# A change to a kernel

A Trainium2 kernel in raw Bass. Each change is traced through the code before it is run; then its result is given, and at the end why.

## The inputs

From the reference program:

~~~python
kernel_name = 'mk_seq_preln_d1_jaxref_r4_71c0b6'
~~~

The reference program's inputs, by name, type and shape:

~~~text
L0_attn_X: float32 [8, 512, 256]
L0_attn_Wq: float32 [256, 1024]
L0_attn_Wk: float32 [256, 256]
L0_attn_Wv: float32 [256, 256]
L0_attn_Wo: float32 [1024, 256]
L0_ffn_ln1_g: float32 [256]
L0_ffn_ln1_b: float32 [256]
L0_ffn_w1: float32 [1024, 256]
L0_ffn_b1: float32 [1024]
L0_ffn_ln2_g: float32 [1024]
L0_ffn_ln2_b: float32 [1024]
L0_ffn_w2: float32 [256, 1024]
L0_ffn_b2: float32 [256]
~~~

## The kernel

This version passes the check below. Parts that the changes do not touch are left out, as marked.

~~~python
from contextlib import ExitStack
import concourse.bass as bass
from concourse import mybir
P = 128
F32 = mybir.dt.float32
F32R = mybir.dt.float32r
BF16 = mybir.dt.bfloat16
ALU = mybir.AluOpType
ACT = mybir.ActivationFunctionType
AX_X = mybir.AxisListType.X
WINDOW = 64
SINK = 4
HD = 64
LN_EPS = 1e-5
MASKED = -1.0e30
TINY = 1.1754943508222875e-38
BIG = 3.0e38
def layer_kernel(nc, X, Wq, Wk, Wv, Wo, ln1_g, ln1_b, w1, b1, ln2_g, ln2_b, w2, b2, out):
    B, T, D = X.shape
    NH = Wq.shape[1] // HD
    NKV = Wk.shape[1] // HD
    REP = NH // NKV
    HID = w1.shape[0]
    NQ = T // P
    KD = D // P
    KF = HID // P
    KO = NH * HD // P
# ... lines 28 to 35 stand in the diff
    assert T % P == 0 and REP == 4 and NQ == 4 and KD == 2 and P == 2 * WINDOW
    x_tiles = X.rearrange("b (n p) d -> p (b n) d", p=P)
    out_tiles = out.rearrange("b (n p) d -> p (b n) d", p=P)
    ctx = ExitStack()
    with ctx:
        def sb(name, shape, dt=F32, scope=ctx):
            return scope.enter_context(nc.sbuf_tensor(name, shape, dt))
        def sem(name):
            return ctx.enter_context(nc.semaphore(name))
        x_all = sb("x_all", [P, B * NQ, D])
        wq_hi, wq_lo = (sb(f"wq_{s}", [P, KD, NH * HD], F32R) for s in ("hi", "lo"))
        wk_hi, wk_lo = (sb(f"wk_{s}", [P, KD, NKV * HD], F32R) for s in ("hi", "lo"))
        wv_hi, wv_lo = (sb(f"wv_{s}", [P, KD, NKV * HD], F32R) for s in ("hi", "lo"))
        wo_hi, wo_lo = (sb(f"wo_{s}", [P, KO, D], F32R) for s in ("hi", "lo"))
        t1T = sb("t1T", [P, KD, HID], F32R)
        t2T = sb("t2T", [P, KF, D], F32R)
        x_stats = sb("x_stats", [P, B * NQ, 6])
        lnb1 = sb("lnb1", [P, KD])
        lnb2 = sb("lnb2", [P, KF])
        mask_first = sb("mask_first", [P, P])
        mask_rest = sb("mask_rest", [P, KEYS])
        ident = sb("ident", [P, P])
# ... lines 58 to 67 left out
        with setup:
            st_wq = sb("st_wq", [P, KD, NH * HD], scope=setup)
            st_wk = sb("st_wk", [P, KD, NKV * HD], scope=setup)
            st_wv = sb("st_wv", [P, KD, NKV * HD], scope=setup)
            st_wo = sb("st_wo", [P, KO, D], scope=setup)
            st_w1 = sb("st_w1", [P, KF, D], scope=setup)
            st_w2 = sb("st_w2", [P, KD, HID], scope=setup)
# ... lines 75 to 82 left out
            tern = sb("tern", [P, 2, KF * D], BF16, scope=setup)
        attn = ExitStack()
        with attn:
            stats = sb("stats", [P, NQ, 6], scope=attn)
# ... lines 87 to 104 stand in the diff
        ffn = ExitStack()
        with ffn:
            bias1 = sb("bias1", [P, HID], scope=ffn)
            bias2 = sb("bias2", [P, D], scope=ffn)
# ... lines 109 to 119 left out
            fx_hi, fx_lo = (sb(f"fx_{s}", [P, 2, D], F32R, ffn) for s in ("hi", "lo"))
# ... lines 121 to 126 left out
            ht_hi, ht_lo = (sb(f"ht_{s}", [P, HID], F32R, ffn) for s in ("hi", "lo"))
        psum = ExitStack()
        with psum:
            ps_score = [psum.enter_context(nc.psum_tensor(f"ps_score{i}", [P, 512], F32)) for i in range(2)]
# ... lines 131 to 137 stand in the diff
            ps_th = [psum_ffn.enter_context(nc.psum_tensor(f"ps_th{i}", [P, 512], F32)) for i in range(2)]
            ps_tx = psum_ffn.enter_context(nc.psum_tensor("ps_tx", [P, 512], F32))
            ps_o = psum_ffn.enter_context(nc.psum_tensor("ps_o", [P, 512], F32))
        x_loaded = sem("x_loaded")
# ... lines 142 to 151 left out
        tT_ready = sem("tT_ready")
# ... lines 153 to 156 left out
        rstd_ready = sem("rstd_ready")
        xn_ready = sem("xn_ready")
        job_mm = sem("job_mm")
        job_hi = sem("job_hi")
# ... lines 161 to 176 stand in the diff
        fbias_mm = sem("fbias_mm")
        f_chain = sem("f_chain")
        f_pow_in = sem("f_pow_in")
        f_pow_out = sem("f_pow_out")
# ... lines 181 to 193 left out
        scale2_ready = sem("scale2_ready")
        th_mm = sem("th_mm")
        th_hi = sem("th_hi")
        th_free = sem("th_free")
# ... lines 198 to 208 stand in the diff
        NEXT_JOBS = sum(j[2] == 1 for j in ORDER)
        NEXT_HIS = sum(j[2] == 1 for j in HI_ORDER)
        assert JOBS % 2 == 0 and KO == 2 * NKV and NQ == NKV == 4
        PRE, FIRST, MID, LAST, DRAIN = range(5)
        ON = {-1: (MID, LAST, DRAIN), 0: (FIRST, MID, LAST), 1: (PRE, FIRST, MID)}
        def has(phase, rel):
            return phase in ON[rel]
        def at(b, per_batch, offset):
            return b[0] * per_batch + (b[1] * per_batch + offset)
        def jobs_of(phase, s):
            return [j for j in JOBS_AT.get(s, []) if has(phase, j[2])]
        def job_offset(phase, job):
            n = [j for j in ORDER if has(phase, j[2])].index(job)
            return n + (JOBS if phase == PRE else NEXT_JOBS if phase == FIRST else
                        NEXT_JOBS - 4 if phase in (MID, LAST) else -4)
        def hi_offset(phase, job):
            n = [j for j in HI_ORDER if has(phase, j[2])].index(job)
            return n + (HIS if phase == PRE else NEXT_HIS)
        def job_done(phase, b, kind, i):
            job = [j for j in ORDER if j[:2] == (kind, i)][0]
            if job[2] == 1:
                before = {FIRST: PRE, MID: MID, LAST: MID}[phase]
                return at(b, JOBS, job_offset(before, job) - JOBS + 3)
            return at(b, JOBS, job_offset(phase, job) + 3)
        PAIRS = 2 * UNITS
        HALOS = UNITS - NKV
        ALL_JOBS = B * JOBS
# ... lines 236 to 254 left out
        block = ctx.enter_context(nc.Block())
        @block.sync
        def _(sp):
            sp.dma_start(st_w1[:, :, :], w1.rearrange("(n p) d -> p n d", p=P)).then_inc(w_loaded[1], 16)
            sp.dma_start(st_w2[:, :, :], w2.rearrange("(n p) h -> p n h", p=P)).then_inc(w_loaded[2], 16)
            with nc.allow_non_contiguous_dma(reason="per-partition vectors of the layer norms"):
                sp.dma_start(lnb1[:, :], ln1_b.rearrange("(k p) -> p k", p=P)).then_inc(w_loaded[3], 16)
                sp.dma_start(lnb2[:, :], ln2_b.rearrange("(k p) -> p k", p=P)).then_inc(w_loaded[3], 16)
            with sp.Fori(0, B) as b:
                sp.wait_ge(x_loaded, b * 16 + 16)
# ... lines 265 to 279 stand in the diff
                sp.dma_start(dst[:, :], src.partition_broadcast(P)).then_inc(ffn_loaded, 16)
            with sp.Fori(0, B) as c:
                for j in range(4):
                    sp.wait_ge(o_free, c * 4 + (1 + j + 1))
                    sp.dma_start(out_tiles[:, bass.ds(c * 4 + j, 1), :], f_out[:, j:j + 1, :])\
                      .then_inc(stored[j], 16)
            for j in range(4):
                sp.wait_ge(stored[j], 16 + 16 * B)
        @block.gpsimd
        def _(pool):
            def pool_gate():
                pool.tensor_tensor(gate[:, 0:1], ones[:, 0:1], ones[:, 0:1], ALU.mult)
            n = [0]
            def link(ins):
                n[0] += 1
                ins.then_inc(pool_consts, 1)
# ... lines 296 to 298 left out
            for m in (ident, ident_bf):
# ... lines 300 to 302 left out
            for m in (mask_first, mask_rest):
# ... lines 304 to 306 left out
                lo = SINK if m is mask_first else 0
                link(pool.affine_select(out=m[:, lo:P], in_=m[:, lo:P], compare_op=ALU.is_ge, fill=MASKED,
                                        base=lo + WINDOW - 1, pattern=[[1, P - lo]], channel_multiplier=-1))
            link(pool.affine_select(out=mask_rest[:, P:P + WINDOW], in_=mask_rest[:, P:P + WINDOW],
                                    compare_op=ALU.is_ge, fill=MASKED, base=-1, pattern=[[1, WINDOW]],
# ... lines 312 to 344 stand in the diff
            pool.wait_ge(f_pow_in, 2)
            pool.tensor_tensor(f_r2[:, :], f_var2[:, :], neg_half[:, :], ALU.pow).then_inc(f_pow_out, 1)
            pool.wait_ge(f_chain, 6)
            def step(n, k):
                t = k - 1
                if active(n, t):
# ... lines 351 to 354 left out
                    pool.tensor_tensor(hid[:, t % 4, :], hid[:, t % 4, :], gain2[:, :], ALU.mult).then_inc(hn_ready, 1)
                    pool.tensor_tensor(f_xb[:, t % 4:t % 4 + 1, :], x_all[:, bass.ds(n * 4 + t, 1), :],
                                       bias2[:, :].unsqueeze(1), ALU.add).then_inc(xb_ready, 1)
            tile_loop(pool, step)
        @block.scalar
        def _(act):
            for dst, src in ((st_wq, Wq), (st_wk, Wk), (st_wv, Wv), (st_wo, Wo)):
                act.dma_start(dst[:, :, :], src.rearrange("(k p) n -> p k n", p=P)).then_inc(w_loaded[0], 16)
# ... lines 363 to 367 left out
            for hi, src in ((wq_hi, st_wq), (wk_hi, st_wk), (wv_hi, st_wv), (wo_hi, st_wo)):
                act.activation(hi[:, :, :], src[:, :, :], ACT.Copy).then_inc(hi_ready, 1)
            act.wait_ge(setup_done, 1)
            def hi_part(phase, b, job):
                kind, i, _ = job
                offset = job_offset(phase, job)
# ... lines 374 to 386 stand in the diff
                act.wait_ge(rec_ready, at(b, UNITS, u + 1))
                act.wait_ge(pt_mm, at(b, UNITS, u + 1))
                for j in range(REP):
                    last = act.activation(probs[:, u % 4, j, 0:w], scores[:, u % 2, j, 0:w], ACT.Exp,
                                          bias=neg_max[:, u % 2, j:j + 1], scale=-1.0,
                                          accum_out=row_sum[:, u % 2, j:j + 1])
                last.then_inc(exp_done, 1)
            def copy_pt(b, u):
                act.wait_ge(pt_mm, at(b, UNITS, 4 + u + 1))
                act.wait_ge(y_mm, at(b, UNITS, u + 1))
# ... lines 397 to 420 stand in the diff
            batch_ring(act, body)
            act.wait_ge(job_free, 2 + ALL_JOBS)
            def step(n, k):
                t = k - 3
                if active(n, t):
                    for h in range(2):
                        act.wait_ge(th_mm, n * 8 + (2 * t + h + 1))
                        act.activation(ht_hi[:, 512 * h:512 * h + 512], ps_th[h][:, :], ACT.Copy).then_inc(th_hi, 1)
                t = k + 1
                if active(n, t):
                    act.wait_ge(tx_mm, n * 4 + (t + 1))
                    act.activation(fx_hi[:, t % 2, :], ps_tx[:, 0:D], ACT.Copy).then_inc(tx_hi, 1)
# ... lines 433 to 440 left out
                                   bias=h_negmean[:, t % 4:t % 4 + 1]).then_inc(centred, 1)
            tile_loop(act, step)
        @block.vector
# ... lines 444 to 451 stand in the diff
            steps = [0]
            def link(ins):
                steps[0] += 1
                ins.then_inc(dve_step, 1)
# ... lines 456 to 464 left out
            dve.tensor_scalar(tot_diag[:, :], ident[0:2, 0:2], tot[:, 0:1], None, ALU.mult).then_inc(sums_ready, 1)
            dve.wait_ge(total_ready, 2)
            link(dve.tensor_scalar(wmean[:, :], ps_job[0][:, 0:2], 1.0 / (HID * D), 1e-5, ALU.mult, ALU.max))
            link(dve.reciprocal(wscale[:, :], wmean[:, :]))
            link(dve.reciprocal(winv[:, :], wscale[:, :]))
            link(dve.tensor_tensor(wscale_sq[:, :], wscale[:, :], wscale[:, :], ALU.mult))
            for i, st in enumerate((st_w1, st_w2)):
                flat = st[:, :, :].rearrange("p n d -> p (n d)")
                link(dve.tensor_scalar(pos[:, :], flat, wscale[:, i:i + 1], 0.5, ALU.mult, ALU.is_gt))
                link(dve.tensor_scalar(neg[:, :], flat, wscale[:, i:i + 1], -0.5, ALU.mult, ALU.is_lt))
                dve.tensor_tensor(tern[:, i, :], pos[:, :], neg[:, :], ALU.subtract).then_inc(tern_ready, 1)
                dve.wait_ge(tern_ready, i + 1)
            for i, (lo, hi, src) in enumerate(((wq_lo, wq_hi, st_wq), (wk_lo, wk_hi, st_wk),
                                               (wv_lo, wv_hi, st_wv), (wo_lo, wo_hi, st_wo))):
                dve.wait_ge(hi_ready, i + 1)
                dve.tensor_tensor(lo[:, :, :], src[:, :, :], hi[:, :, :].bitcast(F32), ALU.subtract)
            for i, dst in enumerate((t1T[:, 0, :], t1T[:, 1, :],
# ... lines 482 to 488 stand in the diff
                kind, i, _ = job
                offset = job_offset(phase, job)
                ps = ps_job[offset % 2]
                if job in HI_ORDER:
                    dve.wait_ge(job_hi, at(b, HIS, hi_offset(phase, job) + 1))
# ... lines 494 to 515 stand in the diff
                ins.then_inc(job_free, 1)
            def result_stats(phase, b, qb):
                dve.wait_ge(job_free, at(b, JOBS, job_offset(phase, ("O", NQ + qb, -1)) + 3))
                row = x_all[:, bass.ds(at(b, NQ, qb - NQ), 1), :].rearrange("p o d -> p (o d)")
                dve.bn_stats(x_stats[:, bass.ds(at(b, NQ, qb - NQ), 1), :].rearrange("p o s -> p (o s)"), row)
            def mask_and_max(b, u, pair):
                w = KEYS if u % NQ else P
                mask = mask_rest if u % NQ else mask_first
                if pair == 0:
                    dve.wait_ge(exp_done, at(b, UNITS, u + 1))
                dve.wait_ge(score_mm, at(b, PAIRS, 2 * u + pair + 1))
                dve_gate(1 + (2 * u + pair) % 4)
                for j in (pair, pair + 2):
                    last = dve.tensor_tensor_reduce(
                        scores[:, u % 2, j, 0:w], ps_score[pair][:, (j // 2) * 256:(j // 2) * 256 + w],
                        mask[:, 0:w], -1.0, BIG, ALU.add, ALU.min, neg_max[:, u % 2, j:j + 1])
# ... lines 532 to 555 stand in the diff
                for n in range(NQ):
                    row = x_all[:, bass.ds(at(b, NQ, NQ + n), 1), :].rearrange("p o d -> p (o d)")
                    last = dve.bn_stats(stats[:, n, :], row)
# ... lines 559 to 566 left out
            def normalise(b):
                dve.wait_ge(rstd_ready, at(b, 1, 2))
                for n in range(NQ):
                    row = x_all[:, bass.ds(at(b, NQ, NQ + n), 1), :].rearrange("p o d -> p (o d)")
                    last = dve.tensor_scalar(xn[:, n, :], row, moments[:, n, 0:1], rstd[:, n:n + 1],
                                             ALU.subtract, ALU.mult)
# ... lines 573 to 587 stand in the diff
                    for job in jobs_of(phase, s):
                        lo_part(phase, b, job)
                    if has(phase, 1) and s == LN_STEP:
                        token_stats(b)
                    if has(phase, 1) and s == XN_STEP:
                        normalise(b)
            batch_ring(dve, body)
            dve.wait_ge(job_free, 2 + ALL_JOBS)
            links = [0]
            def step_link(ins):
                links[0] += 1
                ins.then_inc(f_chain, 1)
# ... lines 600 to 606 left out
            step_link(dve.tensor_tensor(f_var2[:, :], f_moments[:, :, 1], f_r1[:, :], ALU.mult))
            step_link(dve.tensor_tensor(f_var2[:, :], f_var2[:, :], f_r1[:, :], ALU.mult))
            dve.tensor_scalar(f_var2[:, :], f_var2[:, :], LN_EPS, None, ALU.add).then_inc(f_pow_in, 1)
            dve.wait_ge(f_pow_out, 2)
            step_link(dve.tensor_tensor(scale1[:, :], f_r1[:, :], f_r2[:, :], ALU.mult))
            dve.tensor_scalar(scale1[:, :], scale1[:, :], winv[:, 0:1], None, ALU.mult)
            dve.wait_ge(ffn_loaded, 64)
            dve.wait_ge(fbias_mm, 1)
            dve.scalar_tensor_tensor(out=bias1[:, :], in0=ps_z[0][:, :], scalar=winv[:, 0:1], in1=bias1[:, :],
                                     op0=ALU.mult, op1=ALU.add)
            step_link(dve.scalar_tensor_tensor(out=bias2[:, :], in0=ps_o[:, 0:D], scalar=winv[:, 1:2],
                                               in1=bias2[:, :], op0=ALU.mult, op1=ALU.add))
            assert links[0] == 6
            def step(n, k):
# ... lines 621 to 628 left out
                if active(n, t):
                    dve.wait_ge(tx_hi, n * 4 + (t + 1))
                    dve.tensor_tensor(fx_lo[:, t % 2, :], ps_tx[:, 0:D], fx_hi[:, t % 2, :].bitcast(F32),
                                      ALU.subtract).then_inc(tx_free, 1)
# ... lines 633 to 638 left out
                if active(n, t):
                    dve.wait_ge(z_mm, n * 4 + (t + 1))
                    dve.scalar_tensor_tensor(out=hid[:, t % 4, :], in0=ps_z[t % 2][:, :],
                                             scalar=scale1[:, bass.ds(n * 4 + t, 1)], in1=bias1[:, :],
                                             op0=ALU.mult, op1=ALU.add).then_inc(z_free, 1)
                t = k - 1
                if active(n, t):
# ... lines 646 to 650 left out
                    dve.tensor_scalar(h_negmean[:, t % 4:t % 4 + 1], h_moments[:, t % 4, 0:1], -1.0, None,
                                      ALU.mult).then_inc(mean_ready, 1)
                    dve.tensor_scalar(h_var[:, t % 4:t % 4 + 1], h_moments[:, t % 4, 1:2], LN_EPS,
                                      wscale_sq[:, 1:2], ALU.add, ALU.mult).then_inc(var_done, 1)
                t = k - 3
                if active(n, t):
# ... lines 657 to 660 left out
                    dve.scalar_tensor_tensor(out=f_out[:, t % 4, :], in0=ps_o[:, 0:D],
                                             scalar=scale2[:, t % 4:t % 4 + 1], in1=f_xb[:, t % 4, :],
                                             op0=ALU.mult, op1=ALU.add).then_inc(o_free, 1)
                t = k + 2
                if active(n, t):
                    row = x_all[:, bass.ds(n * 4 + t, 1), :].rearrange("p o d -> p (o d)")
                    dve.scalar_tensor_tensor(out=f_xm[:, t % 2, :], in0=row,
                                             scalar=f_moments[:, bass.ds(n * 4 + t, 1), 0:1].rearrange("p o d -> p (o d)"),
                                             in1=gain1[:, :], op0=ALU.subtract, op1=ALU.mult).then_inc(xm_ready, 1)
            tile_loop(dve, step)
        @block.tensor
        def _(pe):
            pe.wait_ge(masks_ready, 1)
            pe.wait_ge(sums_ready, 1)
            pe.transpose(ps_job[0][0:2, 0:P], wsum[:, :], ident[:, :]).then_inc(total_ready, 1)
# ... lines 676 to 682 stand in the diff
                        src = tern[:, 0, n * D + i * P:n * D + (i + 1) * P]
                    else:
                        k, d = (i - 2) * (KF // 2) + n // 2, n % 2
                        src = tern[:, 1, d * HID + k * P:d * HID + (k + 1) * P]
                    last = pe.transpose(bank[:, n * P:(n + 1) * P], src, ident_bf[:, :])
                last.then_inc(tern_T, 1)
            pe.wait_ge(setup_done, 1)
            def split_matmul(dst, terms):
                n = len(terms)
                for i, (s_hi, s_lo, m_hi, m_lo) in enumerate(terms):
                    pe.matmul(dst, s_hi, m_hi, start=(i == 0), stop=False)
                    pe.matmul(dst, s_hi, m_lo, start=False, stop=False)
                    last = pe.matmul(dst, s_lo, m_hi, start=False, stop=(i == n - 1))
                return last
            def scores_of(phase, b, u, pair):
                g, qb = divmod(u, NQ)
                w = KEYS if qb else P
                pe.wait_ge(score_free, at(b, PAIRS, 2 * u + pair + 1))
                if pair == 0 and qb == 0:
# ... lines 702 to 719 stand in the diff
                for j in range(REP):
                    last = pe.transpose(ps_pt_own[:, j * P:(j + 1) * P], probs[:, u % 4, j, 0:P], ident[:, :])
                if u % NQ:
                    for j in range(REP):
                        last = pe.transpose(ps_pt_halo[0:HALO, j * P:(j + 1) * P], probs[:, u % 4, j, P:KEYS],
                                            ident[:, :])
                last.then_inc(pt_mm, 1)
            def outputs_of(phase, b, u):
                g, qb = divmod(u % UNITS, NQ)
# ... lines 729 to 743 stand in the diff
                ps = ps_job[offset % 2]
                pe.wait_ge(job_free, at(b, JOBS, offset + 1))
                if kind == "X":
                    pe.wait_ge(xn_ready, at(b, 1, 2))
# ... lines 748 to 775 stand in the diff
            def body(phase, b):
                for s in range(UNITS):
                    if has(phase, 0):
                        scores_of(phase, b, s, 0)
                        scores_of(phase, b, s, 1)
                    if has(phase, 0 if s >= 2 else -1):
# ... lines 782 to 787 stand in the diff
            pe.wait_ge(w_loaded[3], 32)
            pe.wait_ge(job_free, 2 + ALL_JOBS)
            for h in range(2):
                for k in range(KD):
                    pe.matmul(ps_z[0][:, 512 * h:512 * h + 512], lnb1[:, k:k + 1].to_broadcast([P, P]),
                              t1T[:, k, 512 * h:512 * h + 512].bitcast(F32), start=(k == 0), stop=(k == KD - 1))
            for k in range(KF):
                last = pe.matmul(ps_o[:, 0:D], lnb2[:, k:k + 1].to_broadcast([P, P]),
# ... lines 796 to 798 left out
            def ternary_matmul(dst, terms):
                n = len(terms)
                for i, (a_hi, a_lo, w) in enumerate(terms):
                    pe.matmul(dst, a_hi, w, start=(i == 0), stop=False)
                    last = pe.matmul(dst, a_lo, w, start=False, stop=(i == n - 1))
                return last
            def step(n, k):
                t = k - 3
                if active(n, t):
                    pe.wait_ge(hn_ready, n * 4 + (t + 1))
                    for h in range(2):
                        pe.wait_ge(th_free, n * 8 + (2 * t + h + 1))
                        for i in range(4):
                            c = 4 * h + i
                            last = pe.transpose(ps_th[h][:, i * P:(i + 1) * P], hid[:, t % 4, c * P:(c + 1) * P],
                                                ident[:, :])
                        last.then_inc(th_mm, 1)
                t = k + 1
                if active(n, t):
                    pe.wait_ge(xm_ready, n * 4 + (t + 1))
                    pe.wait_ge(tx_free, n * 4 + (t + 1))
                    for i in range(KD):
                        last = pe.transpose(ps_tx[:, i * P:(i + 1) * P], f_xm[:, t % 2, i * P:(i + 1) * P],
                                            ident[:, :])
# ... lines 823 to 859 left out
~~~

## The check

Each version is built for the chip and then run in the instruction-level simulator with its race detector on. The run must end, and the outputs must be finite and agree with the reference within bounds. A version can fail by a data race, a semaphore race, a deadlock, NaN or inf, wrong values, a read of memory that it has not written, or a refusal by the build. The simulator fills memory that was never written with NaN and refuses most reads of bytes that still belong to an earlier tile.

## Change 1, to the kernel above

~~~diff
--- before.py
+++ after.py
@@ -28,8 +28,6 @@
     KM = NKV * HD // P
     HALO = WINDOW + SINK
     KEYS = P + HALO
-    EXT = NQ * KEYS
-    HALF = EXT // 2
     UNITS = NQ * NKV
     NT = B * NQ
     SCALE = 1.0 / HD ** 0.5
@@ -87,18 +85,18 @@
             moments = sb("moments", [P, NQ, 2], scope=attn)
             var_eps = sb("var_eps", [P, NQ], scope=attn)
             rstd = sb("rstd", [P, NQ], scope=attn)
-            xt_hi, xt_lo = (sb(f"xt_{s}", [P, KD, NQ, KEYS], F32R, attn) for s in ("hi", "lo"))
-            q_hi, q_lo = (sb(f"q_{s}", [P, 2, 2, T], F32R, attn) for s in ("hi", "lo"))
-            k_hi, k_lo = (sb(f"k_{s}", [P, KM, EXT], F32R, attn) for s in ("hi", "lo"))
-            ks_hi, ks_lo = (sb(f"ks_{s}", [P, KM, EXT], F32R, attn) for s in ("hi", "lo"))
-            v_own = sb("v_own", [P, NQ, NKV, 2, HD], scope=attn)
-            v_halo = sb("v_halo", [HALO, NQ - 1, NKV, 2, HD], scope=attn)
+            xt_hi, xt_lo = (sb(f"xt_{s}", [P, KD, T], F32R, attn) for s in ("hi", "lo"))
+            qq = sb("qq", [P, 2, REP, T], F32R, attn)
+            kk_hi, kk_lo = (sb(f"kk_{s}", [P, NKV, NQ, KEYS], F32R, attn) for s in ("hi", "lo"))
+            v_own = sb("v_own", [P, NQ, NKV * HD], scope=attn)
+            v_halo = sb("v_halo", [HALO, NQ - 1, NKV * HD], scope=attn)
             scores = sb("scores", [P, 2, REP, KEYS], scope=attn)
             xn = sb("xn", [P, NQ, D], scope=attn)
             probs = sb("probs", [P, 4, REP, KEYS], scope=attn)
             neg_max = sb("neg_max", [P, 2, REP], scope=attn)
             row_sum = sb("row_sum", [P, 2, REP], scope=attn)
-            row_rec = sb("row_rec", [P, 2, REP], scope=attn)
+            row_rec = sb("row_rec", [P, 4, REP], scope=attn)
+            yn = sb("yn", [P, 2, REP * HD], scope=attn)
             pt_own = sb("pt_own", [P, 2, REP * P], scope=attn)
             pt_halo = sb("pt_halo", [HALO, 2, REP * P], scope=attn)
             y_hi, y_lo = (sb(f"y_{s}", [P, NQ, KO // 2, P], F32R, attn) for s in ("hi", "lo"))
@@ -131,7 +129,8 @@
             ps_job = [psum.enter_context(nc.psum_tensor(f"ps_job{i}", [P, 512], F32)) for i in range(2)]
             ps_pt_own = psum.enter_context(nc.psum_tensor("ps_pt_own", [P, 512], F32))
             ps_pt_halo = psum.enter_context(nc.psum_tensor("ps_pt_halo", [P, 512], F32))
-            ps_y = [psum.enter_context(nc.psum_tensor(f"ps_y{i}", [P, 512], F32)) for i in range(2)]
+            ps_y = psum.enter_context(nc.psum_tensor("ps_y", [P, 512], F32))
+            ps_yt = psum.enter_context(nc.psum_tensor("ps_yt", [P, 512], F32))
         psum_ffn = ExitStack()
         with psum_ffn:
             ps_z = [psum_ffn.enter_context(nc.psum_tensor(f"ps_z{i}", [P, 1024], F32)) for i in range(2)]
@@ -161,16 +160,18 @@
         job_free = sem("job_free")
         ext_ready = sem("ext_ready")
         k_swapped = sem("k_swapped")
+        v_moved = sem("v_moved")
         score_mm = sem("score_mm")
         score_free = sem("score_free")
         exp_done = sem("exp_done")
         rec_chain = sem("rec_chain")
         rec_ready = sem("rec_ready")
-        probs_ready = sem("probs_ready")
         pt_mm = sem("pt_mm")
         pt_own_done = sem("pt_own_done")
         pt_halo_done = sem("pt_halo_done")
         y_mm = sem("y_mm")
+        yn_ready = sem("yn_ready")
+        yt_mm = sem("yt_mm")
         y_hi_done = sem("y_hi_done")
         y_free = sem("y_free")
         ffn_loaded = sem("ffn_loaded")
@@ -198,11 +199,13 @@
         o_mm = sem("o_mm")
         o_free = sem("o_free")
         stored = [sem(f"stored{i}") for i in range(4)]
-        JOBS_AT = {0: [("V", 1, 0), ("Q", 2, 0)], 1: [("O", 4, -1), ("V", 2, 0)], 2: [("O", 5, -1), ("Q", 3, 0)],
-                   3: [("O", 6, -1), ("V", 3, 0)], 4: [("O", 7, -1), ("K", 2, 0)], 5: [("K", 3, 0), ("Q", 4, 0)],
-                   6: [("Q", 5, 0)], 7: [("Q", 6, 0)], 8: [("Q", 7, 0)], 9: [("X", 0, 1), ("X", 1, 1), ("O", 0, 0)],
-                   10: [("O", 1, 0)], 11: [("O", 2, 0), ("K", 0, 1)], 12: [("O", 3, 0), ("K", 1, 1)], 13: [("Q", 0, 1)], 14: [("Q", 1, 1)], 15: [("V", 0, 1)]}
-        LN_STEP, POW_STEP, XN_STEP, HALO_STEP = 5, 5, 7, 8
+        JOBS_AT = {0: [("V", 1, 0), ("Q", 2, 0)], 1: [("V", 2, 0), ("Q", 3, 0)], 2: [("O", 4, -1), ("V", 3, 0)],
+                   3: [("O", 5, -1)], 4: [("O", 6, -1), ("K", 1, 0)], 5: [("O", 7, -1), ("Q", 4, 0)],
+                   6: [("Q", 5, 0)], 7: [("Q", 6, 0)], 8: [("Q", 7, 0)], 9: [("X", 0, 1), ("X", 1, 1)],
+                   10: [("O", 0, 0), ("K", 0, 1)], 11: [("O", 1, 0)], 12: [("O", 2, 0), ("Q", 0, 1)],
+                   13: [("O", 3, 0), ("Q", 1, 1)], 15: [("V", 0, 1)]}
+        LN_STEP, POW_STEP, XN_STEP = 5, 6, 7
+        HALO_STEPS = {5: ("K", 1, 0), 11: ("K", 0, 1)}
         ORDER = [j for s in range(UNITS) for j in JOBS_AT.get(s, [])]
         HI_ORDER = [j for j in ORDER if j[0] in "QXK"]
         JOBS, HIS = len(ORDER), len(HI_ORDER)
@@ -265,15 +268,23 @@
                 sp.dma_start(x_all[:, bass.ds(b * NQ, NQ), :], x_tiles[:, bass.ds(b * NQ, NQ), :])\
                   .then_inc(x_loaded, 16)
             def swap_keys(count, m):
+                sp.wait_ge(ext_ready, count)
+                lower, upper = slice(0, HD), slice(HD, P)
+                for kk in (kk_hi, kk_lo):
+                    for g, src, dst in ((2 * m, lower, upper), (2 * m + 1, upper, lower)):
+                        sp.dma_start(kk[dst, g, :, :].bitcast(F32), kk[src, g, :, :].bitcast(F32))\
+                          .then_inc(k_swapped, 16)
+            def move_values(count, i):
                 sp.wait_ge(job_free, count)
-                for src, dst in ((k_hi, ks_hi), (k_lo, ks_lo)):
-                    sp.dma_start(dst[0:HD, m, :].bitcast(F32), src[HD:P, m, :].bitcast(F32)).then_inc(k_swapped, 16)
-                    sp.dma_start(dst[HD:P, m, :].bitcast(F32), src[0:HD, m, :].bitcast(F32)).then_inc(k_swapped, 16)
+                sp.dma_start(v_halo[0:WINDOW, i - 1, :], v_own[P - WINDOW:P, i - 1, :]).then_inc(v_moved, 16)
+                sp.dma_start(v_halo[WINDOW:HALO, i - 1, :], v_own[0:SINK, 0, :]).then_inc(v_moved, 16)
             def body(phase, b):
                 for s in range(UNITS):
                     for job in jobs_of(phase, s):
-                        if job[0] == "K" and job[1] % 2:
-                            swap_keys(at(b, JOBS, job_offset(phase, job) + 3), job[1] // 2)
+                        if job[0] == "K":
+                            swap_keys(at(b, KM, 2 if job[1] else 3), job[1])
+                        if job[0] == "V" and job[1]:
+                            move_values(at(b, JOBS, job_offset(phase, job) + 3), job[1])
             batch_ring(sp, body)
             sp.wait_ge(job_free, 2 + ALL_JOBS)
             for dst, src in ((bias1, b1), (bias2, b2), (gain1, ln1_g), (gain2, ln2_g)):
@@ -312,33 +323,27 @@
                                     channel_multiplier=-1))
             pool.memset(gate[:, 31:32], 0.0).then_inc(masks_ready, 1)
             pool.wait_ge(setup_done, 1)
-            for xt in (xt_hi, xt_lo):
-                for k in range(KD):
-                    pool.memset(xt[:, k, 0, P:KEYS].bitcast(F32), 0.0)
+            for kk in (kk_hi, kk_lo):
+                pool.memset(kk[:, :, 0, P:KEYS].bitcast(F32), 0.0)
             def power(b):
                 pool.wait_ge(var_ready, at(b, 1, 2))
                 pool.tensor_tensor(rstd[:, :], var_eps[:, :], neg_half[:, 0:NQ], ALU.pow).then_inc(rstd_ready, 1)
-            def halo_columns(count):
+            def halo_columns(count, m):
                 pool.wait_ge(job_free, count)
                 pool_gate()
-                for k in range(KD):
-                    for xt in (xt_hi, xt_lo):
-                        pool.tensor_copy(xt[:, k, 1:NQ, P:P + WINDOW], xt[:, k, 0:NQ - 1, WINDOW:P])
-                        last = pool.tensor_copy(xt[:, k, 1:NQ, P + WINDOW:KEYS],
-                                                xt[:, k, 0:1, 0:SINK].to_broadcast([P, NQ - 1, SINK]))
+                for g, rows in ((2 * m, slice(0, HD)), (2 * m + 1, slice(HD, P))):
+                    for kk in (kk_hi, kk_lo):
+                        pool.tensor_copy(kk[rows, g, 1:NQ, P:P + WINDOW], kk[rows, g, 0:NQ - 1, WINDOW:P])
+                        last = pool.tensor_copy(kk[rows, g, 1:NQ, P + WINDOW:KEYS],
+                                                kk[rows, g, 0:1, 0:SINK].to_broadcast([HD, NQ - 1, SINK]))
                 last.then_inc(ext_ready, 1)
             def body(phase, b):
                 for s in range(UNITS):
-                    if has(phase, 0):
-                        w = KEYS if s % NQ else P
-                        pool.wait_ge(rec_ready, at(b, UNITS, 2 + s + 1))
-                        pool.tensor_tensor(probs[:, s % 4, :, 0:w], probs[:, s % 4, :, 0:w],
-                                           row_rec[:, s % 2, :].unsqueeze(2).to_broadcast([P, REP, w]), ALU.mult)\
-                            .then_inc(probs_ready, 1)
+                    if s in HALO_STEPS and has(phase, HALO_STEPS[s][2]):
+                        job = HALO_STEPS[s]
+                        halo_columns(at(b, JOBS, job_offset(phase, job) + 3), job[1])
                     if has(phase, 1) and s == POW_STEP:
                         power(b)
-                    if has(phase, 1) and s == HALO_STEP:
-                        halo_columns(at(b, JOBS, job_offset(phase, ("X", KD - 1, 1)) + 3))
             batch_ring(pool, body)
             pool.wait_ge(f_pow_in, 1)
             pool.tensor_tensor(f_r1[:, :], f_var[:, :], neg_half[:, :], ALU.pow).then_inc(f_pow_out, 1)
@@ -374,13 +379,17 @@
                 ps = ps_job[offset % 2]
                 act.wait_ge(job_mm, at(b, JOBS, offset + 1))
                 if kind == "X":
-                    act.activation(xt_hi[:, i, :, 0:P], ps[:, :].rearrange("p (n t) -> p n t", n=NQ), ACT.Copy)\
-                       .then_inc(job_hi, 1)
-                elif kind == "K":
-                    m, h = divmod(i, 2)
-                    act.activation(k_hi[:, m, h * HALF:(h + 1) * HALF], ps[:, 0:HALF], ACT.Copy).then_inc(job_hi, 1)
-                elif kind == "Q":
-                    act.activation(q_hi[:, i // 2 % 2, i % 2, :], ps[:, :], ACT.Copy, scale=SCALE).then_inc(job_hi, 1)
+                    act.activation(xt_hi[:, i, :], ps[:, :], ACT.Copy).then_inc(job_hi, 1)
+                    return
+                for half in range(2):
+                    rows = slice(half * HD, (half + 1) * HD)
+                    if kind == "K":
+                        last = act.activation(kk_hi[rows, 2 * i + half, :, 0:P],
+                                              ps[rows, :].rearrange("p (n t) -> p n t", n=NQ), ACT.Copy)
+                    else:
+                        last = act.activation(qq[rows, i // 2 % 2, i % 2 * 2 + half, :], ps[rows, :], ACT.Copy,
+                                              scale=SCALE)
+                last.then_inc(job_hi, 1)
             def exps(b, u):
                 w = KEYS if u % NQ else P
                 act.wait_ge(score_free, at(b, PAIRS, 2 + 2 * u + 2))
@@ -397,24 +406,21 @@
                 act.activation(pt_own[:, u % 2, :], ps_pt_own[:, :], ACT.Copy).then_inc(pt_own_done, 1)
             def y_hi_part(phase, b, u):
                 g, qb = divmod(u % UNITS, NQ)
-                act.wait_ge(y_mm, at(b, UNITS, 2 + u + 1))
+                act.wait_ge(yt_mm, at(b, UNITS, 2 + u + 1))
                 if 0 <= u < NQ and has(phase, -1):
                     act.wait_ge(job_mm, at(b, JOBS, job_offset(phase, ("O", NQ + qb, -1)) + 1))
                 elif u >= 0 and g == 2:
                     act.wait_ge(job_mm, at(b, JOBS, job_offset(phase, ("O", qb, 0)) + 1))
-                for half in range(2):
-                    rows = slice(half * HD, (half + 1) * HD)
-                    src = ps_y[u % 2][rows, :].rearrange("p (m h q) -> p m h q", m=2, h=2)[:, :, half, :]
-                    last = act.activation(y_hi[rows, qb, g % 2 * 2:g % 2 * 2 + 2, :], src, ACT.Copy)
-                last.then_inc(y_hi_done, 1)
+                act.activation(y_hi[:, qb, g % 2 * 2:g % 2 * 2 + 2, :],
+                               ps_yt[:, 0:2 * P].rearrange("p (k t) -> p k t", k=2), ACT.Copy).then_inc(y_hi_done, 1)
             def body(phase, b):
                 for s in range(UNITS):
                     if has(phase, 0):
                         exps(b, s)
                     if has(phase, 0 if s >= 2 else -1):
                         copy_pt(b, s - 2)
-                    if has(phase, 0 if s >= 3 else -1):
-                        y_hi_part(phase, b, s - 3)
+                    if has(phase, 0 if s >= 4 else -1):
+                        y_hi_part(phase, b, s - 4)
                     for job in jobs_of(phase, s):
                         if job in HI_ORDER:
                             hi_part(phase, b, job)
@@ -444,8 +450,8 @@
         def _(dve):
             def dve_gate(i=0):
                 dve.memset(gate[:, 1 + i:2 + i], 0.0)
-            for i, (s, n) in enumerate(((job_free, 2), (score_free, 2), (exp_done, 2), (rec_ready, 2), (probs_ready, 2),
-                         (pt_mm, 4), (pt_own_done, 1), (pt_halo_done, 1), (y_mm, 2), (y_free, 2),
+            for i, (s, n) in enumerate(((job_free, 2), (score_free, 2), (exp_done, 2), (rec_ready, 2), (yn_ready, 4), (yt_mm, 2),
+                         (pt_mm, 4), (pt_own_done, 1), (pt_halo_done, 1), (y_mm, 2), (y_free, 1),
                          (tx_free, 1), (th_free, 2), (z_free, 2), (o_free, 1), (x_loaded, 16),
                          *((x, 16) for x in stored))):
                 dve.memset(gate[:, 8 + i:9 + i], 0.0).then_inc(s, n)
@@ -482,7 +488,7 @@
                                      t2T[:, 0:KF // 2, :].rearrange("p k d -> p (k d)"),
                                      t2T[:, KF // 2:KF, :].rearrange("p k d -> p (k d)"))):
                 dve.wait_ge(tern_T, i + 1)
-                dve.tensor_copy(dst, (ps_score + ps_y)[i][:, :].bitcast(BF16)).then_inc(tT_ready, 1)
+                dve.tensor_copy(dst, (*ps_score, ps_y, ps_yt)[i][:, :].bitcast(BF16)).then_inc(tT_ready, 1)
             dve.memset(gate[:, 7:8], 0.0).then_inc(setup_done, 1)
             dve.wait_ge(setup_done, 1)
             def lo_part(phase, b, job):
@@ -494,22 +500,21 @@
                 else:
                     dve.wait_ge(job_mm, at(b, JOBS, offset + 1))
                 if kind == "X":
-                    ins = dve.tensor_tensor(xt_lo[:, i, :, 0:P], ps[:, :].rearrange("p (n t) -> p n t", n=NQ),
-                                            xt_hi[:, i, :, 0:P].bitcast(F32), ALU.subtract)
-                elif kind == "K":
-                    m, h = divmod(i, 2)
-                    cols = slice(h * HALF, (h + 1) * HALF)
-                    ins = dve.tensor_tensor(k_lo[:, m, cols], ps[:, 0:HALF], k_hi[:, m, cols].bitcast(F32),
-                                            ALU.subtract)
-                elif kind == "Q":
-                    ins = dve.scalar_tensor_tensor(out=q_lo[:, i // 2 % 2, i % 2, :], in0=ps[:, :], scalar=SCALE,
-                                                   in1=q_hi[:, i // 2 % 2, i % 2, :].bitcast(F32), op0=ALU.mult, op1=ALU.subtract)
+                    ins = dve.tensor_tensor(xt_lo[:, i, :], ps[:, :], xt_hi[:, i, :].bitcast(F32), ALU.subtract)
+                elif kind in "KQ":
+                    for half in range(2):
+                        rows, other = slice(half * HD, (half + 1) * HD), slice((1 - half) * HD, (2 - half) * HD)
+                        if kind == "K":
+                            ins = dve.tensor_tensor(kk_lo[rows, 2 * i + half, :, 0:P],
+                                                    ps[rows, :].rearrange("p (n t) -> p n t", n=NQ),
+                                                    kk_hi[rows, 2 * i + half, :, 0:P].bitcast(F32), ALU.subtract)
+                        else:
+                            slot, j = i // 2 % 2, i % 2 * 2 + half
+                            ins = dve.scalar_tensor_tensor(out=qq[other, slot, j, :], in0=ps[rows, :], scalar=SCALE,
+                                                           in1=qq[rows, slot, j, :].bitcast(F32),
+                                                           op0=ALU.mult, op1=ALU.subtract)
                 elif kind == "V":
-                    own = ps[:, 0:NKV * HD].rearrange("p (g o d) -> p g o d", g=NKV, o=1)
-                    ins = dve.tensor_copy(v_own[:, i, :, :, :], own.to_broadcast([P, NKV, 2, HD]))
-                    if i:
-                        halo = ps[0:HALO, 256:256 + NKV * HD].rearrange("p (g o d) -> p g o d", g=NKV, o=1)
-                        ins = dve.tensor_copy(v_halo[:, i - 1, :, :, :], halo.to_broadcast([HALO, NKV, 2, HD]))
+                    ins = dve.tensor_copy(v_own[:, i, :], ps[:, 0:NKV * HD])
                 else:
                     row = x_all[:, bass.ds(at(b, NQ, i if i < NQ else i - 2 * NQ), 1), :].rearrange("p o d -> p (o d)")
                     ins = dve.tensor_tensor(row, row, ps[:, 0:D], ALU.add)
@@ -532,24 +537,29 @@
                 last.then_inc(score_free, 1)
             def reciprocals(b, u):
                 dve.wait_ge(exp_done, at(b, UNITS, 2 + u + 1))
-                dve.wait_ge(probs_ready, at(b, UNITS, u + 1))
-                dve.tensor_scalar(row_rec[:, u % 2, :], row_sum[:, u % 2, :], TINY, None, ALU.max)\
+                dve.wait_ge(yn_ready, at(b, UNITS, u + 1))
+                dve.tensor_scalar(row_rec[:, u % 4, :], row_sum[:, u % 2, :], TINY, None, ALU.max)\
                     .then_inc(rec_chain, 1)
                 dve.wait_ge(rec_chain, at(b, UNITS, u + 1))
-                dve.reciprocal(row_rec[:, u % 2, :], row_rec[:, u % 2, :]).then_inc(rec_ready, 1)
+                dve.reciprocal(row_rec[:, u % 4, :], row_rec[:, u % 4, :]).then_inc(rec_ready, 1)
             def copy_pt(b, u):
                 dve.wait_ge(pt_mm, at(b, UNITS, 4 + u + 1))
                 dve.wait_ge(y_mm, at(b, UNITS, u + 1))
                 dve.tensor_copy(pt_halo[:, u % 2, :], ps_pt_halo[0:HALO, :]).then_inc(pt_halo_done, 1)
+            def normalise_outputs(b, u):
+                dve.wait_ge(y_mm, at(b, UNITS, 2 + u + 1))
+                dve.wait_ge(rec_ready, at(b, UNITS, 2 + u + 1))
+                dve.wait_ge(yt_mm, at(b, UNITS, u + 1))
+                dve.tensor_tensor(yn[:, u % 2, :].rearrange("p (j d) -> p j d", j=REP),
+                                   ps_y[:, 0:REP * HD].rearrange("p (j d) -> p j d", j=REP),
+                                   row_rec[:, u % 4, :].unsqueeze(2).to_broadcast([P, REP, HD]), ALU.mult)\
+                    .then_inc(yn_ready, 1)
             def y_lo_part(b, u):
                 g, qb = divmod(u % UNITS, NQ)
                 dve.wait_ge(y_hi_done, at(b, UNITS, u + 1))
-                for half in range(2):
-                    rows = slice(half * HD, (half + 1) * HD)
-                    src = ps_y[u % 2][rows, :].rearrange("p (m h q) -> p m h q", m=2, h=2)[:, :, half, :]
-                    last = dve.tensor_tensor(y_lo[rows, qb, g % 2 * 2:g % 2 * 2 + 2, :], src,
-                                             y_hi[rows, qb, g % 2 * 2:g % 2 * 2 + 2, :].bitcast(F32), ALU.subtract)
-                last.then_inc(y_free, 1)
+                dve.tensor_tensor(y_lo[:, qb, g % 2 * 2:g % 2 * 2 + 2, :],
+                                  ps_yt[:, 0:2 * P].rearrange("p (k t) -> p k t", k=2),
+                                  y_hi[:, qb, g % 2 * 2:g % 2 * 2 + 2, :].bitcast(F32), ALU.subtract).then_inc(y_free, 1)
             CHAIN = 2
             def token_stats(b):
                 dve.wait_ge(x_loaded, at(b, 16, 48))
@@ -573,15 +583,17 @@
                 last.then_inc(xn_ready, 1)
             def body(phase, b):
                 for s in range(UNITS):
+                    if has(phase, 0 if s >= 4 else -1):
+                        normalise_outputs(b, s - 4)
                     if has(phase, 0 if s >= 1 else -1):
                         reciprocals(b, s - 1)
                     if has(phase, 0):
                         mask_and_max(b, s, 0)
                         mask_and_max(b, s, 1)
+                    if has(phase, 0 if s >= 5 else -1):
+                        y_lo_part(b, s - 5)
                     if (s - 2) % NQ and has(phase, 0 if s >= 2 else -1):
                         copy_pt(b, s - 2)
-                    if has(phase, 0 if s >= 4 else -1):
-                        y_lo_part(b, s - 4)
                     for kind, i, _ in jobs_of(phase, s - 1):
                         if kind == "O" and i >= NQ:
                             result_stats(phase, b, i - NQ)
@@ -676,7 +688,7 @@
             pe.wait_ge(sums_ready, 2)
             pe.matmul(ps_job[0][:, 0:2], ones[0:2, :], tot_diag[:, :], start=True, stop=True).then_inc(total_ready, 1)
             for i in range(4):
-                bank = (ps_score + ps_y)[i][:, :].bitcast(BF16)
+                bank = (*ps_score, ps_y, ps_yt)[i][:, :].bitcast(BF16)
                 pe.wait_ge(tern_ready, i // 2 + 1)
                 for n in range(KF):
                     if i < 2:
@@ -702,18 +714,14 @@
                     pe.wait_ge(job_free, job_done(phase, b, "Q", 2 * g + 1))
                     if g % 2 == 0:
                         pe.wait_ge(k_swapped, at(b, 64 * KM, 64 * (g // 2 + 1)))
-                half = pair
                 for j in (pair, pair + 2):
-                    rows = slice(half * HD, (half + 1) * HD)
-                    kh, kl = (k_hi, k_lo) if g % 2 == half else (ks_hi, ks_lo)
-                    last = split_matmul(ps_score[pair][:, (j // 2) * 256:(j // 2) * 256 + w],
-                                        [(q_hi[rows, g % 2, j // 2, qb * P:(qb + 1) * P],
-                                          q_lo[rows, g % 2, j // 2, qb * P:(qb + 1) * P],
-                                          kh[rows, g // 2, qb * KEYS:qb * KEYS + w],
-                                          kl[rows, g // 2, qb * KEYS:qb * KEYS + w])])
+                    dst = ps_score[pair][:, (j // 2) * 256:(j // 2) * 256 + w]
+                    q = qq[:, g % 2, j, qb * P:(qb + 1) * P]
+                    pe.matmul(dst, q, kk_hi[:, g, qb, 0:w], start=True, stop=False)
+                    last = pe.matmul(dst, q, kk_lo[:, g, qb, 0:w], start=False, stop=True)
                 last.then_inc(score_mm, 1)
             def transpose_probs(b, u):
-                pe.wait_ge(probs_ready, at(b, UNITS, 2 + u + 1))
+                pe.wait_ge(exp_done, at(b, UNITS, 2 + u + 1))
                 pe.wait_ge(pt_own_done, at(b, UNITS, u + 1))
                 if u % NQ:
                     pe.wait_ge(pt_halo_done, at(b, HALOS, halos_before(u) + 1))
@@ -729,15 +737,25 @@
                 pe.wait_ge(pt_own_done, at(b, UNITS, 1 + u + 1))
                 if qb:
                     pe.wait_ge(pt_halo_done, at(b, HALOS, 1 + halos_before(u) + 1))
-                pe.wait_ge(y_free, at(b, UNITS, u + 1))
+                pe.wait_ge(yn_ready, at(b, UNITS, 4 + u))
                 if 0 <= u < NQ:
                     pe.wait_ge(job_free, job_done(phase, b, "V", qb))
-                v = v_own[:, qb, g, :, :].rearrange("p t d -> p (t d)")
-                last = pe.matmul(ps_y[u % 2][:, :], v, pt_own[:, u % 2, :], start=True, stop=(qb == 0))
-                if qb:
-                    v = v_halo[:, qb - 1, g, :, :].rearrange("p t d -> p (t d)")
-                    last = pe.matmul(ps_y[u % 2][:, :], v, pt_halo[:, u % 2, :], start=False, stop=True)
+                    if qb:
+                        pe.wait_ge(v_moved, at(b, 32 * (NQ - 1), 32 * qb))
+                for j in range(REP):
+                    dst, cols = ps_y[:, j * HD:(j + 1) * HD], slice(g * HD, (g + 1) * HD)
+                    last = pe.matmul(dst, pt_own[:, u % 2, j * P:(j + 1) * P], v_own[:, qb, cols],
+                                     start=True, stop=(qb == 0))
+                    if qb:
+                        last = pe.matmul(dst, pt_halo[:, u % 2, j * P:(j + 1) * P], v_halo[:, qb - 1, cols],
+                                         start=False, stop=True)
                 last.then_inc(y_mm, 1)
+            def transpose_outputs(b, u):
+                pe.wait_ge(yn_ready, at(b, UNITS, 4 + u + 1))
+                pe.wait_ge(y_free, at(b, UNITS, u + 1))
+                for k in range(2):
+                    last = pe.transpose(ps_yt[:, k * P:(k + 1) * P], yn[:, u % 2, k * P:(k + 1) * P], ident[:, :])
+                last.then_inc(yt_mm, 1)
             def job_product(phase, b, job):
                 kind, i, _ = job
                 offset = job_offset(phase, job)
@@ -748,28 +766,20 @@
                     for n in range(NQ):
                         last = pe.transpose(ps[:, n * P:(n + 1) * P], xn[:, n, i * P:(i + 1) * P], ident[:, :])
                 elif kind == "K":
-                    if i == 0:
-                        pe.wait_ge(ext_ready, at(b, 1, 2))
-                    m, h = divmod(i, 2)
-                    cols = slice(h * (NQ // 2), (h + 1) * (NQ // 2))
-                    last = split_matmul(ps[:, 0:HALF],
-                                        [(wk_hi[:, k, m * P:(m + 1) * P], wk_lo[:, k, m * P:(m + 1) * P],
-                                          xt_hi[:, k, cols, :], xt_lo[:, k, cols, :]) for k in range(KD)])
+                    last = split_matmul(ps[:, :],
+                                        [(wk_hi[:, k, i * P:(i + 1) * P], wk_lo[:, k, i * P:(i + 1) * P],
+                                          xt_hi[:, k, :], xt_lo[:, k, :]) for k in range(KD)])
                 elif kind == "V":
                     last = split_matmul(ps[:, 0:256],
-                                        [(xt_hi[:, k, i, 0:P], xt_lo[:, k, i, 0:P], wv_hi[:, k, :], wv_lo[:, k, :])
-                                         for k in range(KD)])
-                    if i:
-                        last = split_matmul(ps[0:HALO, 256:512],
-                                            [(xt_hi[:, k, i, P:KEYS], xt_lo[:, k, i, P:KEYS],
-                                              wv_hi[:, k, :], wv_lo[:, k, :]) for k in range(KD)])
+                                        [(xt_hi[:, k, i * P:(i + 1) * P], xt_lo[:, k, i * P:(i + 1) * P],
+                                          wv_hi[:, k, :], wv_lo[:, k, :]) for k in range(KD)])
                 elif kind == "Q":
                     last = split_matmul(ps[:, :],
                                         [(wq_hi[:, k, i * P:(i + 1) * P], wq_lo[:, k, i * P:(i + 1) * P],
-                                          xt_hi[:, k, :, 0:P], xt_lo[:, k, :, 0:P]) for k in range(KD)])
+                                          xt_hi[:, k, :], xt_lo[:, k, :]) for k in range(KD)])
                 else:
                     half, qb = divmod(i, NQ)
-                    pe.wait_ge(y_free, at(b, UNITS, 2 + (qb - NQ if half else qb + NQ) + 1))
+                    pe.wait_ge(y_free, at(b, UNITS, 1 + (qb - NQ if half else qb + NQ) + 1))
                     last = split_matmul(ps[:, 0:D], [(y_hi[:, qb, k, :], y_lo[:, qb, k, :], wo_hi[:, half * KO // 2 + k, :],
                                                       wo_lo[:, half * KO // 2 + k, :]) for k in range(KO // 2)])
                 last.then_inc(job_mm, 1)
@@ -782,6 +792,8 @@
                         transpose_probs(b, s - 2)
                     if has(phase, 0 if s >= 3 else -1):
                         outputs_of(phase, b, s - 3)
+                    if has(phase, 0 if s >= 4 else -1):
+                        transpose_outputs(b, s - 4)
                     for job in jobs_of(phase, s):
                         job_product(phase, b, job)
             batch_ring(pe, body)
~~~

### Trace

1. The diff, in order.
 - Constants: EXT and HALF go.
 - SBUF: xt becomes [P,KD,T]. qq [P,2,REP,T] replaces q_hi/q_lo. kk_hi/kk_lo [P,NKV,NQ,KEYS] replace k and ks. v_own and v_halo lose the doubling. row_rec gets 4 slots; yn is new.
 - PSUM: ps_y becomes one bank, ps_yt is new.
 - Semaphores: v_moved, yn_ready, yt_mm are added; probs_ready goes.
 - JOBS_AT, POW_STEP 6 and HALO_STEPS are new.
 - sync: swap_keys waits ext_ready; move_values is new.
 - gpsimd: memset of kk, halo_columns per m; the probability scaling goes.
 - scalar: hi_part by halves, y_hi from ps_yt at s-4.
 - vector: presets, lo_part, reciprocals, normalise_outputs, y_lo at s-5.
 - tensor: two-matmul scores, outputs with P as stationary operand, transpose_outputs.

2. Space. Bytes per partition, old against new: xt 2·2·4·196·4=12544 to 2·2·512·4=8192. q 2·4·512·4=16384; qq 2·4·512·4=16384. k and ks 4·2·784·4=25088; kk 2·4·784·4=25088. v_own 8192 to 4096; v_halo 6144 to 3072. yn adds 2048 and row_rec 32. The sum shrinks. PSUM: 2+2+2+1+1=8 banks, as before.

3. Does the score algebra hold? Act writes `qq[rows, slot, i%2*2+half]` = hi on rows of half. Vector writes lo into `qq[other, ...]`. Head j has hi in half j%2 and lo in the other. The score is q^T·kk with kk holding k_g in both halves: (hi+lo)·(k_hi+k_lo). kk_hi rows 0:64 for even g are written by act, then copied by DMA to the upper half; odd g the other way. `(2*m, lower, upper), (2*m+1, upper, lower)` matches `rows` and `2*i+half`. Both halves hold k_g, so the score is full precision.

4. Is each new vector operand legal? `out=qq[other]`, `in0=ps[rows]`, `in1=qq[rows]`: output at partition 64 with inputs at 0. in0 is PSUM and in1 SBUF, so there is one SBUF input and one PSUM input, both at the same start. The Trainium skill's Vector page forbids no output in another quadrant; its hang clause needs two SBUF inputs in different quadrants. K: all at the same rows. normalise_outputs: ps_y (PSUM) and row_rec (SBUF) are legal. Pool copies touch only SBUF.

5. Do score matmuls use legal operands? qq is F32R [128 rows,128], kk F32R, w=128 or 196, dst in one bank at columns 0 or 256. Two groups in a bank are sequential, each complete before the next start, so the bit-clearing of the second does not disturb the finished first.

6. Outputs: four groups per bank at columns j·64, each `start=True` then stop before the next. Sequential, so sound. Operands pt_own and v_own are both F32. Result is [q, 64], row q, so row_rec per partition fits. pt_halo has 68 partitions, v_halo 68: matches.

7. V halo. Window keys for block qb are the previous block's rows 64..127, then the sinks, rows 0..3 of block 0. `v_halo[0:64] <- v_own[64:128, i-1]`, `v_halo[64:68] <- v_own[0:4, 0]`: same order as halo_columns `0:NQ-1, WINDOW:P` then `0:SINK`. In move_values(i) the wait is job_free for V i, later than V i-1 in queue order, for V jobs V0(s15,+1), V1, V2, V3. For qb=1 the mask_rest applies as before.

8. V reuse. Next batch's V0 at s=15 (rel 1) overwrites v_own[:,0] at lo_part. Who still reads v_own[:,0]? outputs_of of u=12 (g=3, qb=0) is issued at s=15 in PE before job_product V0, so the copy follows job_mm, which follows it in PE order. MATMULs complete in program order by the skill's TensorE page. The DMAs reading v_own[:,0] are v_moved increments from this batch: outputs_of u=1..3 waited on v_moved to 96 for this batch. PE waited, and the vector's job_mm wait carries that. V1 next batch at s=0: previous readers of v_own[:,1] are u=13 (s=16→0 of the next, issued as rel -1 before jobs). v_halo[:,0] was read by u=13 also; the DMA waits job_free of V1, after job_mm. V2 at s=1: u=14 issued s=1 before jobs. V3 at s=2: u=15 at s=2 before jobs. Closed.

9. v_moved counting: `at(b, 96, 32*qb)`. Do increments of different DMAs meet the wait? Wait for 32 could be met by partial increments of V2's pair: V1's pair has 32, V2's DMAs are issued without waiting for the first pair. DMA for V2 waits job_free only. A partial 16 of V2 plus partial of V1 could meet 32. The same for k_swapped: all four DMAs of one m give 64; m=1's wait for 128 total; the m=1 DMAs wait for ext_ready of m=1 at step 5, and scores of g=0 at step 0 already waited for 64 before. Is V2's DMA issued before v_moved≥32 is observed? V2's job is in PE at s=1, after scores; outputs_of u=1 waits v_moved 32 at s=4. V1, V2, V3 jobs run at s=0,1,2, so all three pairs can be in flight when u=1's wait at s=4 asks for 32. Nothing on sync waits for v_moved between pairs.

10. Is that unordered in fact? Sync's waits in move_values are `sp.wait_ge(job_free, count)` only; between V1 and V2 no k_swapped or v_moved wait appears. The DMA page says completion is not FIFO per issuing engine and two in-flight DMAs sharing one semaphore can meet a threshold early. V1's two DMAs (64 and 4 rows, with k of 16 and 4) and V2's two can interleave: some increments of V2's first can help make up the 32 with V1's sink rows missing. So the wait for 32 can be met by different increments: a semaphore race, on timing possible but by structure certain.

11. Does the passing code show this pattern? ffn_loaded has several DMAs but is awaited as a total of 64, all of them. x_loaded is awaited per step, and sync's loop waits `b*16+16` before the next DMA. `stored` is per slot. w_loaded[0]'s wait is not printed. The old k_swapped: odd K jobs with 64 each; old K3 (m=1) at s=5 came after scores at s=0 had waited for the m=0 swap, since K3's job in PE follows that wait. So that code kept one group in flight per threshold; v_moved breaks this.

12. Remaining places. ext_ready: `at(b, KM, 2 if job[1] else 3)`: PRE K0 gives 1; batch 0's K1 gives 2, next K0 gives 3. With `at` at PRE's b unprinted, 3 minus KM=2 fits 1. Y pipeline: yn_ready preset 4; outputs u waits 4+u, meaning normalise u-1 done, so single ps_y is free. yt_mm preset 2, y_free preset 1, yn two slots guarded by `yt_mm u+1`. row_rec of 4 slots guarded by `yn_ready u+1` = normalise u-4. The probs buffer for u-4 is guarded by pt_mm. Pool's memset of kk columns P:KEYS of qb 0 is never read for w=P, though the DMA copies it, and ext_ready orders it. kk_hi reuse by K0 at s=10 (rel 1): scores of g=1 end at s=7; sound. qq slot reuse: Q4 at s=5 follows scores g=0 at s≤3; sound.

13. Forecast: ranking the findings, the v_moved wait is the only open one, met in the first batch whatever the values turn out to be. The race detector checks precisely whether different increments can meet a wait. The forecast is a semaphore race at PE's wait on v_moved.

Verdict before the run: it fails with a semaphore race (chance of passing: 14 in 100).

### Result

The version failed with a data race.

~~~text
RaceCondition: Single-core race (core 0)
READ(xt_hi) without proper synchronization with prior op WRITE(xt_hi) which is Activation instruction #12, but this READ is only synchronized with Activation instructions through #11.
Prior Instruction I-463 : ACT Activation wait:S[job_mm]>=2 out=[dt.float32r@xt_hi_set+512:[[1024, 128], [1, 512]]] in=[dt.float32@ps_job1_set:[[512, 128], [1, 512]], 0, 1, 0] func=ActivationFunctionType.Copy  update:S[job_hi]++1
Current Instruction I-3653 :  PE Matmult out=[dt.float32@ps_job0_set:[[512, 128], [1, 512]]] in=[dt.float32r@xt_hi_set+512:[[1024, 128], [1, 512]], dt.float32r@wk_hi_set+256:[[512, 128], [1, 128]]] start_tensor_calc=False stop_tensor_calc=False tile_size=(128, 128) tile_position=(0, 0) 
~~~

## Trying a fix

I-463 is the hi copy of X1 into `xt_hi` from `ps_job1` (`job_mm` >= 2). I-3653 reads `xt_hi` and `wk_hi` at k = 1 for K0 into `ps_job0`. In PRE the jobs are X0, X1, K0 at 0, 1, 2. K0's own wait asks `job_free` >= 3: preset 2 plus X0 only. X1 needs 4, which Q0 is first to ask. Change 1 dropped the K wait on `ext_ready`, which had followed X1. Elsewhere O0 stands between, so K0 is covered. K0 must wait for X1's `job_free`, which also orders `xt_lo`; `ext_ready` now follows K0 and would deadlock. The other unordered wait printed is `v_moved`, found in steps 9 and 10: V1 to V3 are in flight together, so each wait must count all 96.

~~~diff
--- before.py
+++ after.py
@@ -742,5 +742,5 @@
                     pe.wait_ge(job_free, job_done(phase, b, "V", qb))
                     if qb:
-                        pe.wait_ge(v_moved, at(b, 32 * (NQ - 1), 32 * qb))
+                        pe.wait_ge(v_moved, at(b, 32 * (NQ - 1), 32 * (NQ - 1)))
                 for j in range(REP):
                     dst, cols = ps_y[:, j * HD:(j + 1) * HD], slice(g * HD, (g + 1) * HD)
@@ -767,4 +767,6 @@
                         last = pe.transpose(ps[:, n * P:(n + 1) * P], xn[:, n, i * P:(i + 1) * P], ident[:, :])
                 elif kind == "K":
+                    if i == 0:
+                        pe.wait_ge(job_free, at(b, JOBS, job_offset(phase, ("X", KD - 1, 1)) + 3))
                     last = split_matmul(ps[:, :],
                                         [(wk_hi[:, k, i * P:(i + 1) * P], wk_lo[:, k, i * P:(i + 1) * P],
~~~

In PRE K0 now waits for `job_free` 4, which follows both halves of X1; vector reaches that without K0, so no cycle arises. The `v_moved` wait of unit 1 at step 4 asks for all six copies of the batch, whose V3 job is issued at step 2, and the next batch's copies follow it. No space or preset changes. The risk left is a further fault in the new output pipeline or in left-out lines; a pass is likelier than not. Chance of passing: 76 in 100.

The patched version failed with a data race.

~~~text
RaceCondition: Serialization hazard (Pool instruction with Q7 core 4 reading SBUF partitions 64-79 then Pool instruction with Q7 core 0 reading SBUF partitions 64-79): the earlier instruction is Pool instruction #23 and engine Pool is only synchronized with Pool instructions through #22 when the current instruction issues; two Q7 cores both reading, or both writing, the same 16 SBUF partitions at the same time can corrupt data and hang the Pool engine (seen on trn2 hardware). Make the Pool engine wait for the earlier instruction's completion before it issues the current one.
Earlier instruction:
I-258 :  PL TensorTensor wait:S[job_free]>=5 out=[dt.float32@gate_set:[[32, 128], [1, 1]]] in=[dt.float32@ones_set:[[128, 128], [1, 1]], dt.float32@ones_set:[[128, 128], [1, 1]]] op=AluOpType.mult 
Current instruction:
[cut]
~~~

### A second try, on top of the first

The `xt_hi` race is gone; a fault it hid now shows, which the first patch did not address. In PRE `halo_columns` for K0 waits `job_free` >= 5, then `pool_gate` (I-258, #23) spans 128 partitions, so core 4 reads 64-79. The current instruction is cut, but it is likely a copy with `rows` HD to P: its cores count from 64, so core 0 reads 64-79. Change 1 set this off with half-height copies. The power before the gate, #22, is synchronized. A gate on partitions 0 to 63 shares none with those copies and keeps carrying the wait. The reverse order has the same slip: after the K1 halo of step 5, `power` at step 6 spans 128 partitions and waits only `var_ready`. Pool must wait for its own `ext_ready` count after the copies.

~~~diff
--- before.py
+++ after.py
@@ -300,5 +300,5 @@
         def _(pool):
             def pool_gate():
-                pool.tensor_tensor(gate[:, 0:1], ones[:, 0:1], ones[:, 0:1], ALU.mult)
+                pool.tensor_tensor(gate[0:HD, 0:1], ones[0:HD, 0:1], ones[0:HD, 0:1], ALU.mult)
             n = [0]
             def link(ins):
@@ -329,5 +329,5 @@
                 pool.wait_ge(var_ready, at(b, 1, 2))
                 pool.tensor_tensor(rstd[:, :], var_eps[:, :], neg_half[:, 0:NQ], ALU.pow).then_inc(rstd_ready, 1)
-            def halo_columns(count, m):
+            def halo_columns(count, m, done):
                 pool.wait_ge(job_free, count)
                 pool_gate()
@@ -338,9 +338,11 @@
                                                 kk[rows, g, 0:1, 0:SINK].to_broadcast([HD, NQ - 1, SINK]))
                 last.then_inc(ext_ready, 1)
+                pool.wait_ge(ext_ready, done)
             def body(phase, b):
                 for s in range(UNITS):
                     if s in HALO_STEPS and has(phase, HALO_STEPS[s][2]):
                         job = HALO_STEPS[s]
-                        halo_columns(at(b, JOBS, job_offset(phase, job) + 3), job[1])
+                        halo_columns(at(b, JOBS, job_offset(phase, job) + 3), job[1],
+                                     at(b, KM, 2 if job[1] else 3))
                     if has(phase, 1) and s == POW_STEP:
                         power(b)
~~~

The gate and the lower copies use cores 0 to 3 on partitions 0 to 63, so the upper copies meet no other core there. The added wait asks 1 in PRE, then 2 and 3 in batch 0, the counts that sync already uses, and only Pool's own finished copies feed it, so it cannot deadlock. It also covers the instructions after the ring. The risk left is another hidden fault in later phases or a left-out line. Chance of passing: 73 in 100.

The patched version passed the check.

The pass shows that no reported fault remains; it is no run on a chip. The `xt_hi` and Pool patches cure their faults. The `v_moved` line, not tested alone, orders more than needed: unit 1 waits for V2's and V3's copies too. "Each wait must count all 96" is false, since a semaphore per pair would do. No run reported the reverse order, copies before `power`; the `ext_ready` wait closes it by ending the overlap of Pool's last copies with `power`, in which two cores could serve partitions 64 to 127.

## Why change 1 failed

The ring wait `pe.wait_ge(job_free, at(b, JOBS, offset + 1))` proves only that the job two places earlier is finished. What protected `xt` before was Pool's `job_free` wait for X1, handed on through `ext_ready`. The Trainium skill's architecture page says that engines synchronise only through semaphores, so a chip could multiply stale data.

The second fault has another rule: a Pool instruction's Q7 cores are counted from the operand's start partition, so a full-height instruction and one that starts at partition 64 serve the same partitions with different cores. The skill's GPSIMD page adds that consecutive Pool instructions are no barrier between cores. Before the change `halo_columns` copied full-height `xt` slices from partition 0, so each core kept its own 16 partitions. The hazard of two cores on the same 16 partitions is real on trn2.

The trace in hindsight. No step looked at the waits of `job_product`'s K branch; step 8 names the function only to place V0 in PE's order. Step 1's tensor line omits that hunk, and step 12 takes up `ext_ready` only for the key swap, never asking what the removed `pe.wait_ge(ext_ready, at(b, 1, 2))` had ordered. Listing PRE's jobs from `ON` and the new `JOBS_AT` would have shown the gap.

Step 4 passed the Pool copies with "touch only SBUF" and did not ask which cores serve an operand that starts at partition 64.

Steps 9 and 10 name another fault, the shared `v_moved`. Two or three pairs can be in flight when PE waits for 32, and the increments of a later pair are ordered neither after that wait nor after the ones it counts. No run reported it: the first stopped earlier, and the first try already changed the line. The patched version does not have it, because each wait asks for the batch's full 96. Step 13 was wrong to call it the only open finding, and its ranking missed that PRE comes before any V1 to V3 job.

To carry over. When a change removes a wait, list every earlier write it ordered, including those reached through another engine. Then recount the remaining ring wait in each phase of the software pipeline, the prologue with its missing jobs above all. When it makes a Pool operand start at another partition, recount the Q7 cores against the Pool instructions before and after it that no wait on completion separates from it.
